# A change to a kernel

A Trainium2 kernel in raw Bass. Each change is traced through the code before it is run; then its result is given, and at the end why.

## The inputs

From the reference program:

~~~python
kernel_name = 'mk_xattn_ffn_d1_seqx_r4_282c24'
~~~

The reference program's inputs, by name, type and shape:

~~~text
x: float32 [32, 256, 256]
ctx_1024: float32 [32, 120, 256]
L0_xattn_Wq: float32 [256, 256]
L0_xattn_Wk: float32 [256, 256]
L0_xattn_Wv: float32 [256, 256]
L0_xattn_Wp: float32 [256, 256]
L0_xattn_bp: float32 [256]
L0_ffn_norm_weight: float32 [256]
L0_ffn_router_weight: float32 [16, 256]
L0_ffn_router_bias: float32 [16]
L0_ffn_fc1_weight: float32 [16, 1024, 256]
L0_ffn_fc1_bias: float32 [16, 1024]
L0_ffn_fc2_weight: float32 [16, 256, 1024]
L0_ffn_fc2_bias: float32 [16, 256]
~~~

## The kernel

This version passes the check below. Parts that the changes do not touch are left out, as marked.

~~~python
import concourse.bass as bass
from concourse import mybir
from contextlib import ExitStack
FP32 = mybir.dt.float32
FP32R = mybir.dt.float32r
BF16 = mybir.dt.bfloat16
FP16 = mybir.dt.float16
I32 = mybir.dt.int32
U32 = mybir.dt.uint32
ALU = mybir.AluOpType
ACT = mybir.ActivationFunctionType
AX = mybir.AxisListType
P = 128
B, S, D = 32, 256, 256
# ... lines 15 to 17 left out
TB = S // P
N = B * S
NT = N // P
E = 16
F = 1024
KF = F // P
CAP = N // E
NC = 8
CT = N // NC
TC = NT // NC
GT = CAP // P
EG = 4
SA, SB = 32, 16
# ... lines 31 to 39 left out
def attention_phase(nc, ctx, sem, bank, ident, L, search_consts, x, ctxT, wq, wk, wv, wp, bp, nw, rw, rb, out, xn_table):
    def sb(name, shape, dt):
        return ctx.enter_context(nc.sbuf_tensor(name, shape, dt))
    def pair(name, shape, dt):
        return [sb(f"{name}{u}", shape, dt) for u in range(2)]
# ... lines 45 to 53 left out
    X = pair("X", [P, TB, D], FP32)
# ... lines 55 to 112 left out
    pool_passed, dve_passed, sp_passed = sem("pool_passed"), sem("dve_passed"), sem("sp_passed")
# ... lines 114 to 131 left out
    block = ctx.enter_context(nc.Block())
    @block.sync
    def _(sp):
# ... lines 135 to 159 left out
        def step(i, c):
# ... lines 161 to 200 left out
            def rows():
# ... lines 202 to 243 left out
    def _(pool):
        pool.memset(ident[:, :], 0.0).then_inc(pool_const, 1)
        pool.wait_ge(pool_const, 1)
        pool.affine_select(out=ident[:, :], in_=ident[:, :], compare_op=ALU.not_equal, fill=1.0, base=0,
                           pattern=[[-1, P]], channel_multiplier=1).then_inc(pool_const, 1)
# ... lines 249 to 307 left out
    def _(act):
        act.wait_ge(pool_const, NCONST)
        act.activation(warm[:, :], minus_half[:, 0:1], ACT.Exp)
        def step(i, c):
# ... lines 312 to 325 left out
            def rows():
# ... lines 327 to 331 left out
            def maxima():
                b, u, j, live = batch(i, c, -1)
                if live:
                    act.wait_ge(nmT_done, b + 1)
                    before = batch(i, c, 0)
# ... lines 337 to 339 left out
            def queries():
                b, u, j, live = batch(i, c, -2)
                if live:
                    act.wait_ge(q_done, b + 1)
                    before = batch(i, c, -1)
# ... lines 345 to 353 left out
            def keys():
                b, u, j, live = batch(i, c, -2)
                if live:
                    act.wait_ge(k_done, b + 1)
                    before = batch(i, c, -1)
# ... lines 359 to 393 left out
    def _(dve):
# ... lines 395 to 399 left out
        def step(i, c):
            def statistics(src, bn, mv, t0, stats_a, ready):
# ... lines 402 to 404 left out
                dve.sem_inc(dve_passed, 1)
# ... lines 406 to 408 left out
            def row_sums(g):
                b, u, j, live = batch(i, c, 0)
                if live:
# ... lines 412 to 414 left out
                    dve.reciprocal(RR[:, g, :], RC[:, g, :]).then_inc(rr_ready, 1)
            def low_queries():
                b, u, j, live = batch(i, c, -2)
                if live:
                    dve.wait_ge(qh_ready, b + 1)
                    before = batch(i, c, -1)
                    if before[3]:
                        dve.wait_ge(qx_moved[before[1]], 16 * 4 * (before[2] + 1))
                    dve.tensor_tensor(QL[:, :, :], query_bank[:, :].rearrange("p (e q) -> p e q", q=S),
                                      QH[:, :, :].bitcast(FP32), ALU.subtract).then_inc(ql_ready, 1)
            def rows():
# ... lines 426 to 429 left out
            def keep_logits():
                b, u, j, live = batch(i, c, 4)
                if live:
                    dve.wait_ge(logit_done, b + 1)
                    dve.tensor_tensor(L[:, bass.ds(TB * b, TB), :],
                                      logit_bank[:, 0:TB * E].rearrange("p (t e) -> p t e", e=E),
                                      rb_sb[:, :].rearrange("p (o e) -> p o e", o=1).to_broadcast([P, TB, E]),
                                      ALU.add).then_inc(logit_ready, 1)
            def low_keys():
                b, u, j, live = batch(i, c, -3)
                if live:
                    dve.wait_ge(kh_ready, b + 1)
                    before = batch(i, c, -2)
                    if before[3]:
                        dve.wait_ge(kx_moved[before[1]], 16 * 3 * (before[2] + 1))
# ... lines 445 to 449 left out
            def row_max(q):
                b, u, j, live = batch(i, c, -1)
                if live:
# ... lines 453 to 456 left out
                    dve.tensor_reduce(NM[u][:, t, :].rearrange("p (f n e) -> p n e f", n=HN, e=HE)[:, n, :, :],
                                      smax_bank[q % 2][:, 0:4 * M].rearrange("p (e f m) -> p e f m", f=HALVES, m=M),
                                      axis=AX.X, op=ALU.max, negate=True).then_inc(max_ready, 1)
            def residual():
                b, u, j, live = batch(i, c, 1)
                if live:
# ... lines 463 to 466 left out
                    dve.tensor_tensor(X1[u][:, :, :], proj_bank[:, :].rearrange("p (t d) -> p t d", d=D), XB[u][:, :, :],
                                      ALU.add).then_inc(x1_ready, 1)
# ... lines 469 to 483 left out
    def _(pe):
        pe.wait_ge(pool_const, 2)
        pe.wait_ge(wk_loaded, 16)
        def step(i, c):
# ... lines 488 to 506 left out
            def rows():
# ... lines 508 to 664 left out
def search_constants(pool, consts, same_e, same_e_below, same_e16, zero_row):
    pool.memset(same_e[:, :], 0.0).then_inc(consts, 1)
    pool.memset(zero_row[:, :], 0.0).then_inc(consts, 1)
    n = 2
    for k in range(-(NC - 1), NC):
        pool.wait_ge(consts, n)
        pool.affine_select(out=same_e[:, :], in_=same_e[:, :], compare_op=ALU.not_equal, fill=1.0, base=k * E,
                           pattern=[[-1, P]], channel_multiplier=1).then_inc(consts, 1)
        n += 1
    pool.wait_ge(consts, n)
    pool.affine_select(out=same_e_below[:, :], in_=same_e[:, :], compare_op=ALU.is_gt, fill=0.0, base=0,
                       pattern=[[1, P]], channel_multiplier=-1).then_inc(consts, 1)
    pool.tensor_copy(same_e16[:, :], same_e[:, :]).then_inc(consts, 1)
def sum_experts(eng, tree, src, ready):
    for k, dst in enumerate(tree):
        w = E >> (k + 1)
        if k:
# ... lines 682 to 688 stand in the diff
    LP = sb("LP", [P, TC, NC * E], FP32)
# ... lines 690 to 698 stand in the diff
    count16 = sb("count16", [P, 1], FP16)
    counts = sb("counts", [P, 2], FP32)
    need = sb("need", [P, 8], FP32)
    tree = [sb(f"tree{k}", [P, NT, E >> (k + 1)], FP32) for k in range(4)]
    expl = sb("expl", [P, NT, E], FP32)
# ... lines 704 to 716 stand in the diff
        sp.dma_start(front["W1"][:, :, :], w1T[0:1, :, :].rearrange("o (k p) f -> p (o k) f", p=P)) \
            .then_inc(front["w1_loaded"], 16)
        sp.dma_start(front["W2"][:, :, :], w2T[0:1, :, :].rearrange("o (k p) d -> p (o k) d", p=P)) \
# ... lines 720 to 725 stand in the diff
        pool.tensor_tensor(expl[:, :, :], L[:, :, :], mx[:, :, :].to_broadcast([P, NT, E]), ALU.subtract) \
            .then_inc(lx_ready, 1)
        pool.wait_ge(ex_ready, 1)
        sum_experts(pool, tree, expl, sum_ready)
        for w in ("1", "2"):
            pool.wait_ge(front[f"w{w}h_ready"], 1)
            pool.tensor_tensor(front[f"W{w}L"][:, :, :], front[f"W{w}"][:, :, :], front[f"W{w}H"][:, :, :].bitcast(FP32),
                               ALU.subtract).then_inc(front[f"w{w}l_ready"], 1)
        pool.wait_ge(rsm_ready, 1)
        pool.tensor_tensor(probs[:, :, :], expl[:, :, :], rsm[:, :, :].to_broadcast([P, NT, E]), ALU.mult) \
            .then_inc(probs_ready, 1)
    @block.scalar
    def _(act):
        act.wait_ge(lx_ready, 1)
        act.activation(expl[:, :, :], expl[:, :, :], ACT.Exp).then_inc(ex_ready, 1)
        for w in ("1", "2"):
            act.wait_ge(front[f"w{w}_loaded"], 16)
            act.activation(front[f"W{w}H"][:, :, :], front[f"W{w}"][:, :, :], ACT.Copy).then_inc(front[f"w{w}h_ready"], 1)
    @block.vector
    def _(dve):
        n = [0]
        def then(ins):
            n[0] += 1
            ins.then_inc(step_dve, 1)
            dve.wait_ge(step_dve, n[0])
        dve.tensor_copy(LP[:, :, :].rearrange("p j (c e) -> p j c e", e=E),
                        L[:, :, :].rearrange("p (c j) e -> p j c e", j=TC)).then_inc(lp_ready, 1)
        dve.tensor_reduce(mx[:, :, 0], L[:, :, :], axis=AX.X, op=ALU.max).then_inc(mx_ready, 1)
# ... lines 754 to 765 left out
        base = n[0]
        def decide(turn, r):
            m = 3 * ROUNDS * turn + (base + 3 * r)
            dve.tensor_scalar(junk[:, :], LT[:, :], cand[:, :].bitcast(FP32), None, ALU.is_ge, ALU.add,
                              accum_out=count16[:, :]).then_inc(count_ready, 1)
# ... lines 771 to 773 left out
            dve.tensor_tensor(both[:, :], cand[:, :], bit[(r + 1) % 2][:, :], ALU.bitwise_xor).then_inc(step_dve, 1)
            dve.wait_ge(total_done, ROUNDS * turn + (r + 2))
            dve.tensor_scalar(missed[:, :], cnt_bank[:, 0:1], GMAX, bit[r % 2][:, :], ALU.is_lt, ALU.mult) \
                .then_inc(step_dve, 1)
            dve.wait_ge(step_dve, m + 2)
            dve.tensor_tensor(cand[:, :], both[:, :], missed[:, :], ALU.bitwise_xor).then_inc(step_dve, 1)
            dve.wait_ge(step_dve, m + 3)
# ... lines 781 to 787 left out
        dve.reciprocal(rsm[:, :, :], tree[3][:, :, :]).then_inc(rsm_ready, 1)
        thr = cand[:, :].bitcast(FP32)
        dve.tensor_scalar(gt[:, :], LT[:, :], thr, None, ALU.is_gt, ALU.add, accum_out=counts[:, 0:1]) \
            .then_inc(step_dve, 1)
        dve.tensor_scalar(eq[:, :], LT[:, :], thr, None, ALU.is_equal, ALU.add, accum_out=counts[:, 1:2]) \
            .then_inc(step_dve, 1)
        n[0] += 2
        dve.wait_ge(step_dve, n[0])
        dve.sem_inc(count_ready, 1)
        dve.wait_ge(total_done, 33)
        then(dve.tensor_copy(need[:, 0:4], cnt_bank[:, 0:4]))
        then(dve.tensor_scalar(need[:, 4:5], need[:, 0:1], -1.0, float(CAP), ALU.mult, ALU.add))
        then(dve.tensor_tensor(need[:, 5:6], need[:, 3:4], need[:, 4:5], ALU.min))
        then(dve.tensor_tensor(need[:, 6:7], need[:, 5:6], need[:, 2:3], ALU.add))
# ... lines 802 to 809 stand in the diff
        for j in range(TC):
            ins = pe.transpose(logits_t[j // 4][:, P * (j % 4):P * (j % 4 + 1)],
                               LP[:, j, :], ident[:, :])
        ins.then_inc(lt_done, 1)
        def total(turn, r):
            pe.wait_ge(count_ready, ROUNDS * turn + (r + 1))
            pe.matmul(cnt_bank[:, 0:1], same_e16[:, :], count16[:, :], start=True, stop=True).then_inc(total_done, 1)
        for r in range(32 % ROUNDS or ROUNDS):
            total(0, r)
        with pe.Fori(1, 32 // ROUNDS) as turn:
            for r in range(ROUNDS):
                total(turn, r)
# ... lines 822 to 830 stand in the diff
    return {
        "W1": sb("W1", [P, KD, F], FP32), "W2": sb("W2", [P, KF, D], FP32),
# ... lines 833 to 1008 stand in the diff
    XTH, XTL = pair("XTH", [P, KD, CAP], FP32R), pair("XTL", [P, KD, CAP], FP32R)
    HF = [sb(f"HF{n}", [P, CAP], FP32) for n in range(4)]
    HH, HL = pair("HH", [P, KF, CAP], FP32R), pair("HL", [P, KF, CAP], FP32R)
    Y0 = sb("Y0", [P, GT, D], FP32)
    C = pair("C", [P, GT, D], FP32)
# ... lines 1014 to 1029 stand in the diff
        def load_1(e):
            sp.wait_ge(w1l_ready, e)
            sp.dma_start(W1[:, :, :], w1T[bass.ds(e, 1), :, :].rearrange("o (k p) f -> p (o k) f", p=P)) \
                .then_inc(w1_loaded, 16)
        def load_2(e):
            sp.wait_ge(w2l_ready, e)
            sp.dma_start(W2[:, :, :], w2T[bass.ds(e, 1), :, :].rearrange("o (k p) d -> p (o k) d", p=P)) \
                .then_inc(w2_loaded, 16)
        def load_b(e, u, first=False):
            if not first:
                sp.wait_ge(y0_ready, e - 1)
            sp.dma_start(B2[u][:, :], b2[bass.ds(e, 1), :].to_broadcast([P, D])).then_inc(b2_loaded[u], 16)
        load_1(1)
# ... lines 1043 to 1048 stand in the diff
                load_2(2 * i + u)
# ... lines 1050 to 1069 stand in the diff
            if not first:
                pool.wait_ge(added, 16 * GT * e)
            pool.sem_inc(pool_passed, 1)
            for g in range(GT):
# ... lines 1074 to 1084 stand in the diff
        add_up(E // 2 - 2, 1, False)
        add_up(E // 2 - 1, 0, False)
        for half, ready, count in ((0, c_half, 1), (1, c_ready, E)):
            pool.wait_ge(ready, count)
            if half == 0:
                pool.wait_ge(added, 16 * GT * (E - 1))
            pool.sem_inc(pool_passed, 1)
            for g in range(2 * half, 2 * half + 2):
                pool.indirect_dma_start(out=out, in_=C[1][:, g, :], in_offset=None, compute_op=ALU.add,
                                        out_offset=bass.IndirectOffsetOnAxis(ap=IO[1][:, g:g + 1], axis=0)) \
                    .then_inc(added, 16)
# ... lines 1096 to 1108 stand in the diff
                dve.wait_ge(h_done, KF * e)
            dve.tensor_tensor(W1L[:, :, :], W1[:, :, :], W1H[:, :, :].bitcast(FP32), ALU.subtract).then_inc(w1l_ready, 1)
        def split_2(e, first=False):
# ... lines 1112 to 1115 left out
        def columns(i, u):
            e = 2 * i + u
            dve.wait_ge(xt_done, e + 1)
# ... lines 1119 to 1126 left out
        def keep_gates(i, u):
            e = 2 * i + u
            if not isinstance(e, int) or e >= 2:
                dve.wait_ge(c_ready, e - 1)
            dve.wait_ge(gates_gathered[u], 16 * GT * (i + 1))
            dve.tensor_copy(GK[u][:, :], G[u][:, :]).then_inc(gk_ready, 1)
# ... lines 1133 to 1138 left out
        def contributions(i, u, first=False):
            e = 2 * i + u
            if not first:
# ... lines 1142 to 1148 stand in the diff
                ins = dve.tensor_tensor(Y0[:, 2 * j:2 * j + 2, :], y_bank[j][:, :].rearrange("p (g d) -> p g d", d=D),
                                        B2[u][:, :].rearrange("p (o d) -> p o d", o=1).to_broadcast([P, 2, D]), ALU.add)
            ins.then_inc(y0_ready, 1)
            dve.wait_ge(y0_ready, e + 1)
            for g in range(GT):
                ins = dve.tensor_scalar(C[u][:, g, :], Y0[:, g, :], GK[u][:, g:g + 1], None, ALU.mult)
            ins.then_inc(c_ready, 1)
        def turn(i, u, ahead=True, first=False):
# ... lines 1157 to 1176 stand in the diff
        turn(1, 0, first=True)
        turn(1, 1, first=True)
        with dve.Fori(2, E // 2 - 1) as i:
            turn(i, 0)
            turn(i, 1)
        turn(E // 2 - 1, 0)
        turn(E // 2 - 1, 1, ahead=False)
        split_2(E - 1)
# ... lines 1185 to 1191 stand in the diff
            dve.tensor_tensor(Y0[:, 2 * half:2 * half + 2, :], y_bank[half][:, :].rearrange("p (g d) -> p g d", d=D),
                              B2[1][:, :].rearrange("p (o d) -> p o d", o=1).to_broadcast([P, 2, D]), ALU.add) \
                .then_inc(y0_ready, 1)
# ... lines 1195 to 1199 left out
    def _(act):
        act.wait_ge(c_loaded, 32)
        def split_1(e, first=False):
            act.wait_ge(w1_loaded, 16 * (e + 1))
            if not first:
                act.wait_ge(h_done, KF * e)
            act.activation(W1H[:, :, :], W1[:, :, :], ACT.Copy).then_inc(w1h_ready, 1)
        def split_2(e, first=False):
            act.wait_ge(w2_loaded, 16 * (e + 1))
            if not first:
                act.wait_ge(y_done, e)
            act.activation(W2H[:, :, :], W2[:, :, :], ACT.Copy).then_inc(w2h_ready, 1)
        def hidden(i, u, first):
            e = 2 * i + u
            def high(f):
                act.wait_ge(hf_ready, KF * e + (f + 1))
                act.activation(HH[u][:, f, :], HF[f % 4][:, :], ACT.Copy).then_inc(hh_ready, 1)
            for f in range(KF):
                act.wait_ge(h_done, KF * e + (f + 1))
                if not isinstance(e, int) or e > 0 or f >= 4:
                    act.wait_ge(hl_ready, KF * e + (f - 3))
                act.activation(HF[f % 4][:, :], h_bank[f % 4][:, :], ACT.Gelu,
                               bias=B1[:, bass.ds(KF * e + f, 1)]).then_inc(hf_ready, 1)
                if f == 0 and not first:
                    act.wait_ge(y_done, e - 1)
                if f:
                    high(f - 1)
            high(KF - 1)
        hidden(0, 0, True)
        split_1(1)
        hidden(0, 1, True)
        with act.Fori(1, E // 2) as i:
            for u in range(2):
                split_1(2 * i + u)
                split_2(2 * i + (u - 1))
                hidden(i, u, False)
        split_2(E - 1)
    @block.tensor
    def _(pe):
        def columns(i, u, first):
            e = 2 * i + u
            pe.wait_ge(gathered[u], 16 * GT * (i + 1))
# ... lines 1242 to 1246 left out
            ins.then_inc(xt_done, 1)
# ... lines 1248 to 1263 left out
        def down(i, u, first):
# ... lines 1265 to 1269 left out
            for g in range(GT):
                for f in range(KF):
                    w = slice(g * P, (g + 1) * P)
                    ins = three(y_bank[g // 2][:, (g % 2) * D:(g % 2 + 1) * D], HH[u][:, f, w], HL[u][:, f, w],
                                W2H[:, f, :], W2L[:, f, :], f == 0, f == KF - 1)
# ... lines 1275 to 1280 stand in the diff
        up(0, 1, False)
        columns(1, 0, False)
        down(0, 0, True)
# ... lines 1284 to 1293 left out
        up(E // 2 - 1, 1, False)
        down(E // 2 - 1, 0, False)
        down(E // 2 - 1, 1, False)
# ... lines 1297 to 1309 stand in the diff
        with ExitStack() as phase:
            attention_phase(nc, phase, sem, bank, ident, L, search_consts, x, ctxT, wq, wk, wv, wp, bp, nw, rw, rb, out, xn_table)
        with ExitStack() as routed:
# ... lines 1313 to 1323 stand in the diff
    import concourse.bacc as bacc
    from concourse.bass_utils import run_bass_kernel_spmd
    t = np.ascontiguousarray
# ... lines 1327 to 1349 left out
~~~

## The check

Each version is built for the chip and then run in the instruction-level simulator with its race detector on. The run must end, and the outputs must be finite and agree with the reference within bounds. A version can fail by a data race, a semaphore race, a deadlock, NaN or inf, wrong values, a read of memory that it has not written, or a refusal by the build. The simulator fills memory that was never written with NaN and refuses most reads of bytes that still belong to an earlier tile.

## Change 1, to the kernel above

~~~diff
--- before.py
+++ after.py
@@ -682,7 +682,7 @@
             eng.wait_ge(ready, k)
         eng.tensor_tensor(dst[:, :, :], src[:, :, 0:w], src[:, :, w:2 * w], ALU.add).then_inc(ready, 1)
         src = dst
-def search_phase(nc, ctx, sem, bank, ident, L, probs, front, w1T, b1, w2T, nw, same_e, same_e_below, same_e16, zero_row):
+def search_phase(nc, ctx, sem, bank, ident, L, probs, front, rank_table, w1T, b1, w2T, nw, same_e, same_e_below, same_e16, zero_row):
     def sb(name, shape, dt):
         return ctx.enter_context(nc.sbuf_tensor(name, shape, dt))
     LT = sb("LT", [P, CT], FP32)
@@ -690,9 +690,7 @@
     junk = sb("junk", [P, CT], FP32)
     eq = sb("eq", [P, CT], FP32)
     gt = sb("gt", [P, CT], FP32)
-    prefix = sb("prefix", [P, CT], FP32)
-    chosen = sb("chosen", [P, CT], FP32)
-    slot = sb("slot", [P, CT], FP32)
+    prefix, chosen = front["prefix"], front["chosen"]
     cand, missed, both = (sb(n, [P, 1], U32) for n in ("cand", "missed", "both"))
     bit = [sb(f"bit{u}", [P, 1], U32) for u in range(2)]
     missed_i, cand_i = (sb(n, [P, 1], I32) for n in ("missed_i", "cand_i"))
@@ -704,13 +702,12 @@
     mx, rsm = sb("mx", [P, NT, 1], FP32), sb("rsm", [P, NT, 1], FP32)
     logits_t = bank[0:2]
     cnt_bank = bank[2]
-    slots_t = bank[3:5]
     lp_ready, lt_done = sem("lp_ready"), sem("lt_done")
     step_dve, bit_ready = sem("step_dve"), sem("bit_ready")
     count_ready, total_done = sem("count_ready"), sem("total_done")
     mx_ready, lx_ready, ex_ready = sem("mx_ready"), sem("lx_ready"), sem("ex_ready")
     sum_ready, rsm_ready, probs_ready = sem("sum_ready"), sem("rsm_ready"), sem("probs_ready")
-    slot_ready = sem("slot_ready")
+    prefix_ready = sem("prefix_ready")
     block = ctx.enter_context(nc.Block())
     @block.sync
     def _(sp):
@@ -720,6 +717,8 @@
             .then_inc(front["w2_loaded"], 16)
         sp.dma_start(front["NW"][:, :], nw).then_inc(front["c_loaded"], 16)
         sp.dma_start(front["B1"][:, :], b1).then_inc(front["c_loaded"], 16)
+        sp.wait_ge(prefix_ready, 1)
+        sp.dma_start(rank_table.rearrange("(e c j) p -> c e (j p)", e=E, c=NC), prefix[:, :]).then_inc(front["ranks_stored"], 16)
     @block.gpsimd
     def _(pool):
         pool.wait_ge(mx_ready, 1)
@@ -802,8 +801,8 @@
         then(dve.tensor_tensor_scan(prefix[:, :], eq[:, :], zero_row[:, :], need[:, 3:4], ALU.add, ALU.add))
         then(dve.scalar_tensor_tensor(eq[:, :], prefix[:, :], need[:, 4:5], eq[:, :], ALU.is_le, ALU.mult))
         then(dve.tensor_tensor(chosen[:, :], gt[:, :], eq[:, :], ALU.add))
-        then(dve.tensor_tensor_scan(prefix[:, :], chosen[:, :], zero_row[:, :], need[:, 6:7], ALU.add, ALU.add))
-        dve.tensor_tensor(slot[:, :], prefix[:, :], chosen[:, :], ALU.mult).then_inc(slot_ready, 1)
+        dve.tensor_tensor_scan(prefix[:, :], chosen[:, :], zero_row[:, :], need[:, 6:7], ALU.add, ALU.add) \
+            .then_inc(prefix_ready, 1)
     @block.tensor
     def _(pe):
         pe.wait_ge(lp_ready, 1)
@@ -822,9 +821,6 @@
         pe.wait_ge(count_ready, 33)
         pe.matmul(cnt_bank[:, 0:2], same_e[:, :], counts[:, :], start=True, stop=True)
         pe.matmul(cnt_bank[:, 2:4], same_e_below[:, :], counts[:, :], start=True, stop=True).then_inc(total_done, 1)
-        pe.wait_ge(slot_ready, 1)
-        for j in range(TC):
-            ins = pe.transpose(slots_t[j // 4][:, P * (j % 4):P * (j % 4 + 1)], slot[:, P * j:P * (j + 1)], ident[:, :])
 def front_tensors(nc, ctx, sem):
     def sb(name, shape, dt):
         return ctx.enter_context(nc.sbuf_tensor(name, shape, dt))
@@ -833,176 +829,36 @@
         "W1H": sb("W1H", [P, KD, F], FP32R), "W1L": sb("W1L", [P, KD, F], FP32R),
         "W2H": sb("W2H", [P, KF, D], FP32R), "W2L": sb("W2L", [P, KF, D], FP32R),
         "B1": sb("B1", [P, E * KF], FP32), "NW": sb("NW", [P, KD], FP32),
-        "XG": [sb(f"XG{u}", [P, GT, D], FP32) for u in range(2)],
-        "G": [sb(f"G{u}", [P, GT], FP32) for u in range(2)],
         "w1_loaded": sem("w1_loaded"), "w2_loaded": sem("w2_loaded"), "c_loaded": sem("c_loaded"),
         "w1h_ready": sem("w1h_ready"), "w1l_ready": sem("w1l_ready"),
         "w2h_ready": sem("w2h_ready"), "w2l_ready": sem("w2l_ready"),
-        "ids": [sb(f"ids{g}", [P, SB // GT, 3, GT], I32) for g in range(E // EG)],
-        "gathered": [sem(f"gathered{u}") for u in range(2)], "gates_gathered": [sem(f"gates_gathered{u}") for u in range(2)],
-        "ids_moved": [sem(f"ids_moved{g}") for g in range(E // EG)],
+        "prefix": sb("prefix", [P, CT], FP32), "chosen": sb("chosen", [P, CT], FP32),
+        "ranks_stored": sem("ranks_stored"),
     }
-def slots_phase(nc, ctx, sem, bank, probs, front, idx, gate_table, xn_table):
-    def sb(name, shape, dt):
-        return ctx.enter_context(nc.sbuf_tensor(name, shape, dt))
-    def pair(name, shape, dt):
-        return [sb(f"{name}{u}", shape, dt) for u in range(2)]
-    slot_t = sb("slot_t", [P, NT, E], I32)
-    half_i = pair("half_i", [P, NT, E], I32)
-    slot_a, slot_b = sb("slot_a", [P, NT, E], BF16), sb("slot_b", [P, NT, E], BF16)
-    taken = sb("taken", [P, NT, E], FP32)
-    gates = sb("gates", [P, NT, E], FP32)
-    tree = [sb(f"gate_tree{k}", [P, NT, E >> (k + 1)], FP32) for k in range(4)]
-    no_gate, gate_sum, gate_scale = (sb(n, [P, NT, 1], FP32) for n in ("no_gate", "gate_sum", "gate_scale"))
-    p_col = sb("p_col", [P, 1], FP32)
-    e_col = sb("e_col", [P, E // EG], FP32)
-    t_val = sb("t_val", [P, NT, EG], BF16)
-    hot_a = pair("hot_a", [P, SA, NT * EG], BF16)
-    hot_b = pair("hot_b", [P, SB, NT * EG], BF16)
-    val_b = pair("val_b", [P, 2, SB, NT * EG], BF16)
-    pt = [sb(f"pt{g}", [P, 2, SB], FP32) for g in range(E // EG)]
-    scaled = [sb(f"scaled{g}", [P, 3, SB], FP32) for g in range(E // EG)]
-    ids = front["ids"]
-    slots_t = bank[3:5]
-    idx_bank = bank[5:7]
-    step_dve, consts = sem("slots_dve"), sem("slots_consts")
-    taken_ready, gate_sum_ready, gate_scale_ready = sem("taken_ready"), sem("gate_sum_ready"), sem("gate_scale_ready")
-    slot_t_ready, half_ready = sem("slot_t_ready"), sem("half_ready")
-    hot_b_ready, val_ready, hot_ready = sem("hot_b_ready"), sem("val_ready"), sem("hot_ready")
-    idx_done, ids_ready = sem("idx_done"), sem("ids_ready")
-    gates_ready, gates_stored = sem("gates_ready"), sem("gates_stored")
-    ids_moved, gathered, gates_gathered = front["ids_moved"], front["gathered"], front["gates_gathered"]
-    block = ctx.enter_context(nc.Block())
-    @block.sync
-    def _(sp):
-        sp.wait_ge(gates_ready, 1)
-        sp.dma_start(gate_table.rearrange("(p r) o -> p (r o)", p=P), gates[:, :, :].rearrange("p t e -> p (t e)")) \
-            .then_inc(gates_stored, 16)
-        for g in range(E // EG):
-            sp.wait_ge(ids_ready, 3 * (g + 1))
-            for e in range(EG):
-                sp.dma_start(idx[:, EG * g + e, :, :].rearrange("p k r -> p (k r)"),
-                             ids[g][SA * e:SA * (e + 1), :, :, :].rearrange("a q k r -> a (q k r)")) \
-                    .then_inc(ids_moved[g], 16)
-        sp.wait_ge(gates_stored, 16)
-    @block.gpsimd
-    def _(pool):
-        pool.iota(p_col[:, :], pattern=[[0, 1]], base=0, channel_multiplier=1,
-                  allow_small_or_imprecise_dtypes=True).then_inc(consts, 1)
-        pool.iota(t_val[:, :, :], pattern=[[1, NT], [0, EG]], base=0, channel_multiplier=0,
-                  allow_small_or_imprecise_dtypes=True).then_inc(consts, 1)
-        pool.wait_ge(taken_ready, 1)
-        pool.tensor_tensor(gates[:, :, :], probs[:, :, :], taken[:, :, :], ALU.mult).then_inc(taken_ready, 1)
-        pool.wait_ge(taken_ready, 2)
-        sum_experts(pool, tree, gates, gate_sum_ready)
-        pool.wait_ge(gate_scale_ready, 1)
-        pool.tensor_tensor(gates[:, :, :], probs[:, :, :], gate_scale[:, :, :].to_broadcast([P, NT, E]), ALU.mult) \
-            .then_inc(gates_ready, 1)
-        pool.wait_ge(ids_moved[0], 16 * EG)
-        for e in range(2):
-            for g in range(GT):
-                pool.indirect_dma_start(out=front["XG"][e][:, g, :], out_offset=None, in_=xn_table,
-                                        in_offset=bass.IndirectOffsetOnAxis(ap=idx[:, e, 0, g:g + 1], axis=0)) \
-                    .then_inc(gathered[e], 16)
-        pool.wait_ge(gates_stored, 16)
-        for e in range(2):
-            for g in range(GT):
-                pool.indirect_dma_start(out=front["G"][e][:, g:g + 1], out_offset=None, in_=gate_table,
-                                        in_offset=bass.IndirectOffsetOnAxis(ap=idx[:, e, 2, g:g + 1], axis=0)) \
-                    .then_inc(gates_gathered[e], 16)
-    @block.scalar
-    def _(act):
-        act.wait_ge(consts, 2)
-        for g in range(E // EG):
-            act.wait_ge(hot_b_ready, g + 1)
-            if g >= 2:
-                act.wait_ge(idx_done, g - 1)
-            act.activation(val_b[g % 2][:, 0, :, :], hot_b[g % 2][:, :, :], ACT.Copy, scale=p_col[:, :]) \
-                .then_inc(val_ready, 1)
-    @block.vector
-    def _(dve):
-        n = [0]
-        def then(ins):
-            n[0] += 1
-            ins.then_inc(step_dve, 1)
-            dve.wait_ge(step_dve, n[0])
-        for j in range(TC):
-            ins = dve.tensor_scalar(slot_t[:, j::TC, :],
-                                    slots_t[j // 4][:, P * (j % 4):P * (j % 4 + 1)].rearrange("p (c e) -> p c e", e=E),
-                                    -1.0, None, ALU.add)
-        ins.then_inc(slot_t_ready, 1)
-        dve.wait_ge(slot_t_ready, 1)
-        dve.tensor_scalar(half_i[0][:, :, :], slot_t[:, :, :], 4, None, ALU.arith_shift_right).then_inc(half_ready, 1)
-        dve.tensor_scalar(half_i[1][:, :, :], slot_t[:, :, :], SB - 1, None, ALU.bitwise_and).then_inc(half_ready, 1)
-        dve.wait_ge(half_ready, 2)
-        dve.tensor_copy(slot_a[:, :, :], half_i[0][:, :, :]).then_inc(half_ready, 1)
-        dve.tensor_copy(slot_b[:, :, :], half_i[1][:, :, :]).then_inc(half_ready, 1)
-        dve.tensor_scalar(taken[:, :, :], slot_t[:, :, :], 0.0, None, ALU.is_ge).then_inc(taken_ready, 1)
-        dve.wait_ge(half_ready, 4)
-        dve.wait_ge(consts, 2)
-        def hot(g):
-            es, w = slice(EG * g, EG * (g + 1)), g % 2
-            if g >= 2:
-                dve.wait_ge(idx_done, g - 1)
-            for b in range(SB):
-                ins = dve.tensor_scalar(hot_b[w][:, b, :].rearrange("p (t e) -> p t e", e=EG), slot_b[:, :, es], float(b),
-                                        None, ALU.is_equal)
-            ins.then_inc(hot_b_ready, 1)
-            dve.wait_ge(hot_b_ready, g + 1)
-            dve.tensor_tensor(val_b[w][:, 1, :, :], hot_b[w][:, :, :],
-                              t_val[:, :, :].rearrange("p (o t) e -> p o (t e)", o=1).to_broadcast([P, SB, NT * EG]),
-                              ALU.mult)
-            for a in range(SA):
-                ins = dve.tensor_scalar(hot_a[w][:, a, :].rearrange("p (t e) -> p t e", e=EG), slot_a[:, :, es], float(a),
-                                        None, ALU.is_equal)
-            ins.then_inc(hot_ready, 1)
-        def by_four(a):
-            return a.rearrange("p (q r) -> p q r", r=GT)
-        def finish_ids(g):
-            dve.wait_ge(idx_done, g + 1)
-            if g == 0:
-                dve.wait_ge(consts, 2 + E)
-            then(dve.tensor_copy(pt[g][:, :, :], idx_bank[g % 2][:, 0:2 * SB].rearrange("p (k b) -> p k b", k=2)))
-            dve.tensor_scalar(scaled[g][:, 0, :], pt[g][:, 0, :], float(NT), None, ALU.mult).then_inc(step_dve, 1)
-            dve.tensor_scalar(scaled[g][:, 1, :], pt[g][:, 1, :], float(P), None, ALU.mult).then_inc(step_dve, 1)
-            n[0] += 2
-            dve.wait_ge(step_dve, n[0])
-            dve.tensor_tensor(ids[g][:, :, 0, :], by_four(scaled[g][:, 0, :]), by_four(pt[g][:, 1, :]), ALU.add).then_inc(ids_ready, 1)
-            dve.tensor_tensor(ids[g][:, :, 1, :], by_four(scaled[g][:, 1, :]), by_four(pt[g][:, 0, :]), ALU.add).then_inc(ids_ready, 1)
-            then(dve.tensor_tensor(scaled[g][:, 2, :], scaled[g][:, 0, :], pt[g][:, 1, :], ALU.add))
-            dve.tensor_scalar(ids[g][:, :, 2, :], by_four(scaled[g][:, 2, :]), float(E), e_col[:, g:g + 1], ALU.mult, ALU.add) \
-                .then_inc(ids_ready, 1)
-        hot(0)
-        for e in range(EG):
-            for g in range(E // EG):
-                dve.memset(e_col[SA * e:SA * (e + 1), g:g + 1], float(EG * g + e)).then_inc(consts, 1)
-        dve.wait_ge(gate_sum_ready, 4)
-        then(dve.tensor_scalar(no_gate[:, :, :], tree[3][:, :, :], 0.0, None, ALU.is_equal))
-        then(dve.tensor_tensor(gate_sum[:, :, :], tree[3][:, :, :], no_gate[:, :, :], ALU.add))
-        dve.reciprocal(gate_scale[:, :, :], gate_sum[:, :, :]).then_inc(gate_scale_ready, 1)
-        for g in range(1, E // EG):
-            hot(g)
-            finish_ids(g - 1)
-        finish_ids(E // EG - 1)
-    @block.tensor
-    def _(pe):
-        for g in range(E // EG):
-            pe.wait_ge(hot_ready, g + 1)
-            pe.wait_ge(val_ready, g + 1)
-            if g >= 2:
-                pe.wait_ge(ids_ready, 3 * (g - 1))
-            for t in range(NT):
-                for e in range(EG):
-                    ins = pe.matmul(idx_bank[g % 2][SA * e:SA * (e + 1), 0:2 * SB], hot_a[g % 2][:, :, EG * t + e],
-                                    val_b[g % 2][:, :, :, EG * t + e], start=t == 0, stop=t == NT - 1)
-            ins.then_inc(idx_done, 1)
-def expert_phase(nc, ctx, sem, bank, ident, front, idx, gate_table, xn_table, w1T, w2T, b2, out):
+def expert_phase(nc, ctx, sem, bank, ident, probs, front, rank_table, gate_table, xn_table, w1T, w2T, b2, out):
     def sb(name, shape, dt):
         return ctx.enter_context(nc.sbuf_tensor(name, shape, dt))
     def pair(name, shape, dt):
         return [sb(f"{name}{u}", shape, dt) for u in range(2)]
     W1, W2, W1H, W1L, W2H, W2L, B1, NW = (front[n] for n in ("W1", "W2", "W1H", "W1L", "W2H", "W2L", "B1", "NW"))
-    XG, G, gathered, gates_gathered, ids_moved = (front[n] for n in ("XG", "G", "gathered", "gates_gathered", "ids_moved"))
+    prefix, chosen, ranks_stored = (front[n] for n in ("prefix", "chosen", "ranks_stored"))
+    XG, G = pair("XG", [P, GT, D], FP32), pair("G", [P, GT], FP32)
+    s_col = sb("s_col", [P, GT], FP32)
+    first_row = sb("first_row", [P, 1, E], FP32)
+    ones16 = sb("ones16", [P, P], FP16)
+    spread = sb("spread", [P, E, NC, TC], FP16)
+    ends = sb("ends", [P, E, NT], FP16)
+    below = sb("below", [P, GT, EG, NT], FP16)
+    tile_of = sb("tile_of", [P, E, GT], FP32)
+    row_f, row_of = sb("row_f", [P, E, GT], FP32), sb("row_of", [P, E + 2, GT], I32)
+    RK, RI = pair("RK", [P, GT, P], FP32), pair("RI", [P, GT], I32)
+    before = sb("before", [P, P], FP32)
+    place = pair("place", [P, GT], FP32)
+    out_row = sb("out_row", [P, E, GT], I32)
+    taken = sb("taken", [P, NT, E], FP32)
+    gates = sb("gates", [P, E, NT], FP32)
+    gate_total, no_gate, gate_sum, gate_scale = (sb(n, [P, NT, 1], FP32) for n in
+                                                 ("gate_total", "no_gate", "gate_sum", "gate_scale"))
     B2 = pair("B2", [P, D], FP32)
     II, IG, IO = pair("II", [P, GT], I32), pair("IG", [P, GT], I32), pair("IO", [P, GT], I32)
     GK = pair("GK", [P, GT], FP32)
@@ -1014,16 +870,23 @@
     xt_bank = bank[0:2]
     h_bank = bank[2:6]
     y_bank = bank[6:8]
+    ends_bank, taken_bank = bank[2:4], bank[6:8]
     b2_loaded = [sem(f"b2_loaded{u}") for u in range(2)]
     w1_loaded, w2_loaded, c_loaded = front["w1_loaded"], front["w2_loaded"], front["c_loaded"]
     w1h_ready, w1l_ready, w2h_ready, w2l_ready = (front[n] for n in ("w1h_ready", "w1l_ready", "w2h_ready", "w2l_ready"))
-    idx_ready, idx_out_ready = sem("idx_ready"), sem("idx_out_ready")
+    gathered = [sem(f"gathered{u}") for u in range(2)]
+    gates_gathered = [sem(f"gates_gathered{u}") for u in range(2)]
+    ranked = [sem(f"ranked{u}") for u in range(2)]
+    rank_consts, spread_ready, ends_done, ends_ready = (sem(n) for n in ("rank_consts", "spread_ready", "ends_done", "ends_ready"))
+    below_ready, tile_ready, row_ready = sem("below_ready"), sem("tile_ready"), sem("row_ready")
+    ri_ready, place_ready, idx_ready = sem("ri_ready"), sem("place_ready"), sem("idx_ready")
+    taken_done, gate_step, gates_ready, gates_stored = (sem(n) for n in ("taken_done", "gate_step", "gates_ready", "gates_stored"))
     xt_done, xth_ready, xt_ready = sem("xt_done"), sem("xth_ready"), sem("xt_ready")
     h_done, hf_ready, hh_ready, hl_ready = sem("h_done"), sem("hf_ready"), sem("hh_ready"), sem("hl_ready")
     y_done, y0_ready, c_ready = sem("y_done"), sem("y0_ready"), sem("c_ready")
     added, gk_ready = sem("added"), sem("gk_ready")
     y_half, c_half = sem("y_half"), sem("c_half")
-    pool_passed = sem("pool_passed_e")
+    pool_passed, dve_passed = sem("pool_passed_e"), sem("dve_passed_e")
     block = ctx.enter_context(nc.Block())
     @block.sync
     def _(sp):
@@ -1043,6 +906,9 @@
         load_b(0, 0, True)
         load_b(1, 1, True)
         load_2(1)
+        sp.wait_ge(gates_ready, 1)
+        sp.dma_start(gate_table.rearrange("(p r) o -> p (r o)", p=P), gates[:, :, :].rearrange("p e t -> p (e t)")) \
+            .then_inc(gates_stored, 16)
         with sp.Fori(1, E // 2) as i:
             for u in range(2):
                 load_1(2 * i + u)
@@ -1050,20 +916,33 @@
                 load_b(2 * i + u, u)
     @block.gpsimd
     def _(pool):
-        def gather(i, u):
+        def ranks(i, u, rows, first=False):
             e = 2 * i + u
-            pool.wait_ge(idx_ready, e - 1)
-            pool.wait_ge(xt_done, e - 1)
-            pool.wait_ge(gk_ready, e - 1)
-            pool.sem_inc(pool_passed, 1)
+            if not first:
+                pool.wait_ge(ri_ready, e - 1)
+                pool.sem_inc(pool_passed, 1)
+            for g in range(GT):
+                pool.indirect_dma_start(out=RK[u][:, g, :], out_offset=None, in_=rank_table,
+                                        in_offset=bass.IndirectOffsetOnAxis(ap=rows[:, g:g + 1], axis=0)) \
+                    .then_inc(ranked[u], 16)
+        def gather_rows(u):
             for g in range(GT):
                 pool.indirect_dma_start(out=XG[u][:, g, :], out_offset=None, in_=xn_table,
                                         in_offset=bass.IndirectOffsetOnAxis(ap=II[u][:, g:g + 1], axis=0)) \
                     .then_inc(gathered[u], 16)
+        def gather_gates(u):
             for g in range(GT):
                 pool.indirect_dma_start(out=G[u][:, g:g + 1], out_offset=None, in_=gate_table,
                                         in_offset=bass.IndirectOffsetOnAxis(ap=IG[u][:, g:g + 1], axis=0)) \
                     .then_inc(gates_gathered[u], 16)
+        def gather(i, u):
+            e = 2 * i + u
+            pool.wait_ge(idx_ready, e + 1)
+            pool.wait_ge(xt_done, e - 1)
+            pool.wait_ge(gk_ready, e - 1)
+            pool.sem_inc(pool_passed, 1)
+            gather_rows(u)
+            gather_gates(u)
         def add_up(i, u, first):
             e = 2 * i + u
             pool.wait_ge(c_ready, e + 1)
@@ -1074,11 +953,30 @@
                 pool.indirect_dma_start(out=out, in_=C[u][:, g, :], in_offset=None, compute_op=ALU.add,
                                         out_offset=bass.IndirectOffsetOnAxis(ap=IO[u][:, g:g + 1], axis=0)) \
                     .then_inc(added, 16)
+        pool.iota(s_col[:, :], pattern=[[1, GT]], base=0, channel_multiplier=GT,
+                  allow_small_or_imprecise_dtypes=True).then_inc(rank_consts, 1)
+        pool.iota(first_row[:, :, :], pattern=[[0, 1], [NT, E]], base=0, channel_multiplier=0,
+                  allow_small_or_imprecise_dtypes=True).then_inc(rank_consts, 1)
+        pool.memset(row_of[:, E:E + 2, :], 0).then_inc(rank_consts, 1)
+        pool.wait_ge(ranks_stored, 16)
+        pool.wait_ge(row_ready, 1)
+        for u in range(2):
+            ranks(0, u, row_of[:, u, :], first=True)
+        for u in range(2):
+            pool.wait_ge(idx_ready, u + 1)
+            gather_rows(u)
+        ranks(1, 0, RI[0])
+        pool.wait_ge(gates_stored, 16)
+        for u in range(2):
+            gather_gates(u)
         gather(1, 0)
+        ranks(1, 1, RI[1])
         with pool.Fori(1, E // 2 - 1) as i:
             gather(i, 1)
+            ranks(i + 1, 0, RI[0])
             add_up(i - 1, 0, False)
             gather(i + 1, 0)
+            ranks(i + 1, 1, RI[1])
             add_up(i - 1, 1, False)
         gather(E // 2 - 1, 1)
         add_up(E // 2 - 2, 0, False)
@@ -1096,13 +994,64 @@
         pool.wait_ge(added, 16 * GT * E)
     @block.vector
     def _(dve):
-        def indices(i, u, first):
+        def ends_of(g):
+            es = slice(EG * g, EG * (g + 1))
+            dve.tensor_copy(ends[:, es, :], ends_bank[g // 2][:, g % 2 * EG * NT:(g % 2 + 1) * EG * NT]
+                            .rearrange("p (e t) -> p e t", t=NT)).then_inc(ends_ready, 1)
+        def tiles(g):
+            es = slice(EG * g, EG * (g + 1))
+            dve.wait_ge(ends_ready, g + 1)
+            for r in range(GT):
+                ins = dve.tensor_scalar(below[:, r, :, :], ends[:, es, :], s_col[:, r:r + 1], None, ALU.is_le)
+            ins.then_inc(below_ready, 1)
+            dve.wait_ge(below_ready, g + 1)
+            dve.tensor_reduce(tile_of[:, es, :].rearrange("p e r -> p r e"), below[:, :, :, :], axis=AX.X, op=ALU.add) \
+                .then_inc(tile_ready, 1)
+            dve.wait_ge(tile_ready, 2 * g + 1)
+            dve.tensor_tensor(row_f[:, es, :], tile_of[:, es, :],
+                              first_row[:, :, es].rearrange("p o e -> p e o").to_broadcast([P, EG, GT]), ALU.add) \
+                .then_inc(tile_ready, 1)
+            dve.wait_ge(tile_ready, 2 * g + 2)
+            dve.tensor_copy(row_of[:, es, :], row_f[:, es, :]).then_inc(row_ready, 1)
+        def find(i, u):
             e = 2 * i + u
-            if not first:
+            dve.wait_ge(ranked[u], 16 * GT * (i + 1))
+            if not isinstance(e, int):
+                dve.sem_inc(dve_passed, 1)
+            for r in range(GT):
+                ins = dve.tensor_scalar(before[:, :], RK[u][:, r, :], s_col[:, r:r + 1], None, ALU.is_le, ALU.add,
+                                        accum_out=place[u][:, r:r + 1])
+            ins.then_inc(place_ready, 1)
+            if not isinstance(e, int) or e + 2 < E:
+                dve.tensor_copy(RI[u][:, :], row_of[:, bass.ds(e + 2, 1), :].rearrange("p o r -> p (o r)")).then_inc(ri_ready, 1)
+            if not isinstance(e, int) or e >= 2:
                 dve.wait_ge(gathered[u], 16 * GT * i)
                 dve.wait_ge(gates_gathered[u], 16 * GT * i)
-            dve.tensor_copy(II[u][:, :], idx[:, bass.ds(e, 1), 0, :].rearrange("p o g -> p (o g)"))
-            dve.tensor_copy(IG[u][:, :], idx[:, bass.ds(e, 1), 2, :].rearrange("p o g -> p (o g)")).then_inc(idx_ready, 1)
+            dve.wait_ge(place_ready, e + 1)
+            tile = tile_of[:, bass.ds(e, 1), :].rearrange("p o r -> p (o r)")
+            dve.scalar_tensor_tensor(II[u][:, :], place[u][:, :], float(NT), tile, ALU.mult, ALU.add)
+            dve.scalar_tensor_tensor(IG[u][:, :], place[u][:, :], float(E * NT),
+                                     row_f[:, bass.ds(e, 1), :].rearrange("p o r -> p (o r)"), ALU.mult, ALU.add)
+            dve.scalar_tensor_tensor(out_row[:, bass.ds(e, 1), :].rearrange("p o r -> p (o r)"), tile, float(P), place[u][:, :],
+                                     ALU.mult, ALU.add).then_inc(idx_ready, 1)
+        def gate_values():
+            dve.wait_ge(taken_done, 1)
+            for j in range(TC):
+                ins = dve.tensor_tensor(taken[:, j::TC, :],
+                                        taken_bank[j // 4][:, P * (j % 4):P * (j % 4 + 1)].rearrange("p (c e) -> p c e", e=E),
+                                        probs[:, j::TC, :], ALU.mult)
+            ins.then_inc(gate_step, 1)
+            dve.wait_ge(gate_step, 1)
+            dve.tensor_reduce(gate_total[:, :, 0], taken[:, :, :], axis=AX.X, op=ALU.add).then_inc(gate_step, 1)
+            dve.wait_ge(gate_step, 2)
+            dve.tensor_scalar(no_gate[:, :, :], gate_total[:, :, :], 0.0, None, ALU.is_equal).then_inc(gate_step, 1)
+            dve.wait_ge(gate_step, 3)
+            dve.tensor_tensor(gate_sum[:, :, :], gate_total[:, :, :], no_gate[:, :, :], ALU.add).then_inc(gate_step, 1)
+            dve.wait_ge(gate_step, 4)
+            dve.reciprocal(gate_scale[:, :, :], gate_sum[:, :, :]).then_inc(gate_step, 1)
+            dve.wait_ge(gate_step, 5)
+            dve.tensor_tensor(gates[:, :, :].rearrange("p e t -> p t e"), probs[:, :, :],
+                              gate_scale[:, :, :].to_broadcast([P, NT, E]), ALU.mult).then_inc(gates_ready, 1)
         def split_1(e, first=False):
             dve.wait_ge(w1h_ready, e + 1)
             if not first:
@@ -1142,7 +1091,8 @@
                 dve.wait_ge(added, 16 * GT * (e - 1))
             if not first or u:
                 dve.wait_ge(c_ready, e)
-            dve.tensor_copy(IO[u][:, :], idx[:, bass.ds(e, 1), 1, :].rearrange("p o g -> p (o g)"))
+            dve.wait_ge(idx_ready, e + 1)
+            dve.tensor_copy(IO[u][:, :], out_row[:, bass.ds(e, 1), :].rearrange("p o g -> p (o g)"))
             dve.wait_ge(y_done, e + 1)
             dve.wait_ge(b2_loaded[u], 16 * (i + 1))
             for j in range(2):
@@ -1157,20 +1107,33 @@
             e = 2 * i + u
             split_1(e)
             if ahead:
-                indices(i + u, 1 - u, isinstance(e, int) and e == 2)
+                find(i + u, 1 - u)
             columns(i, u)
             contributions(i - 1, u, first)
             keep_gates(i, u)
             split_2(e - 1)
             hidden(i, u)
+        dve.memset(ones16[:, :], 1.0)
+        dve.tensor_tensor(spread[:, :, :, :], ident[:, :].rearrange("p (c e o) -> p e c o", e=E, o=1).to_broadcast([P, E, NC, TC]),
+                          prefix[:, P - 1:CT:P].rearrange("p (a b j) -> p a b j", a=1, b=1).to_broadcast([P, E, NC, TC]),
+                          ALU.mult).then_inc(spread_ready, 1)
+        dve.wait_ge(rank_consts, 3)
+        dve.wait_ge(ends_done, 1)
+        ends_of(0)
+        tiles(0)
+        for g in range(1, E // EG):
+            ends_of(g)
+        for g in range(1, E // EG):
+            tiles(g)
+        find(0, 0)
+        find(0, 1)
+        gate_values()
         dve.wait_ge(c_loaded, 32)
         columns(0, 0)
-        keep_gates(0, 0)
         hidden(0, 0)
         split_1(1)
-        for g in range(E // EG):
-            dve.wait_ge(ids_moved[g], 16 * EG)
-        indices(1, 0, True)
+        keep_gates(0, 0)
+        find(1, 0)
         columns(0, 1)
         keep_gates(0, 1)
         hidden(0, 1)
@@ -1185,7 +1148,8 @@
         contributions(E // 2 - 1, 0)
         dve.wait_ge(added, 16 * GT * (E - 2))
         dve.wait_ge(c_ready, E - 1)
-        dve.tensor_copy(IO[1][:, :], idx[:, E - 1, 1, :])
+        dve.wait_ge(idx_ready, E)
+        dve.tensor_copy(IO[1][:, :], out_row[:, E - 1, :])
         dve.wait_ge(b2_loaded[1], 16 * (E // 2))
         for half, done, count in ((0, y_half, 1), (1, y_done, E)):
             dve.wait_ge(done, count)
@@ -1275,6 +1239,14 @@
                 if isinstance(e, int) and e == E - 1 and g == 1:
                     ins.then_inc(y_half, 1)
             ins.then_inc(y_done, 1)
+        pe.wait_ge(spread_ready, 1)
+        for k in range(2):
+            ins = pe.matmul(ends_bank[k][:, :], ones16[:, :],
+                            spread[:, E // 2 * k:E // 2 * (k + 1), :, :].rearrange("p e c j -> p (e c j)"), start=True, stop=True)
+        ins.then_inc(ends_done, 1)
+        for j in range(TC):
+            ins = pe.transpose(taken_bank[j // 4][:, P * (j % 4):P * (j % 4 + 1)], chosen[:, P * j:P * (j + 1)], ident[:, :])
+        ins.then_inc(taken_done, 1)
         columns(0, 0, True)
         up(0, 0, True)
         columns(0, 1, False)
@@ -1297,13 +1269,13 @@
 def program(nc, x, ctxT, wq, wk, wv, wp, bp, nw, rw, rb, w1T, b1, w2T, b2, out):
     xn_table = nc.dram_tensor("xn_table", [N, D], FP32, kind="Internal").ap()
     gate_table = nc.dram_tensor("gate_table", [N * E, 1], FP32, kind="Internal").ap()
+    rank_table = nc.dram_tensor("rank_table", [E * NT, P], FP32, kind="Internal").ap()
     with ExitStack() as ctx:
         def sem(name):
             return ctx.enter_context(nc.semaphore(name))
         bank = [ctx.enter_context(nc.psum_tensor(f"bank{n}", [P, 512], FP32)) for n in range(8)]
         ident = ctx.enter_context(nc.sbuf_tensor("ident", [P, P], FP32))
         L = ctx.enter_context(nc.sbuf_tensor("L", [P, NT, E], FP32))
-        idx = ctx.enter_context(nc.sbuf_tensor("idx", [P, E, 3, GT], I32))
         search_consts = [ctx.enter_context(nc.sbuf_tensor(name, shape, dt)) for name, shape, dt in
                          (("same_e", [P, P], FP32), ("same_e_below", [P, P], FP32), ("same_e16", [P, P], FP16),
                           ("zero_row", [P, CT], FP32))]
@@ -1313,11 +1285,9 @@
             probs = routed.enter_context(nc.sbuf_tensor("probs", [P, NT, E], FP32))
             front = front_tensors(nc, routed, sem)
             with ExitStack() as phase:
-                search_phase(nc, phase, sem, bank, ident, L, probs, front, w1T, b1, w2T, nw, *search_consts)
+                search_phase(nc, phase, sem, bank, ident, L, probs, front, rank_table, w1T, b1, w2T, nw, *search_consts)
             with ExitStack() as phase:
-                slots_phase(nc, phase, sem, bank, probs, front, idx, gate_table, xn_table)
-            with ExitStack() as phase:
-                expert_phase(nc, phase, sem, bank, ident, front, idx, gate_table, xn_table,
+                expert_phase(nc, phase, sem, bank, ident, probs, front, rank_table, gate_table, xn_table,
                              w1T, w2T, b2, out.rearrange("b s d -> (b s) d"))
 def kernel(**inputs):
     import numpy as np
~~~

### Trace

1. Diff, in order.
- `search_phase` takes `rank_table`; `prefix`, `chosen` come from `front`; `slot`, `slots_t`, `slot_ready` go; `prefix_ready` comes.
- SP stores `prefix` to `rank_table`, incrementing `ranks_stored`.
- The last scan increments `prefix_ready`; PE loses the slot transposes.
- `front_tensors` drops XG, G, ids and their semaphores.
- `slots_phase` is removed.
- `expert_phase` gains rank buffers, `ends_bank` (banks 2-3), `taken_bank` (banks 6-7) and new semaphores.
- SP stores `gates`; Pool gains `ranks` and split gathers; DVE gains `ends_of`, `tiles`, `find`, `gate_values`; IO is copied from `out_row`; PE gains two matmuls and eight transposes.
- `program` adds the DRAM table and drops `idx`.

2. Constants: N=8192, NT=64, TC=8, CT=1024, CAP=512, GT=4. `prefix` sits on partition c·16+e, column 128j+p, tile t=8c+j. The store goes to `"(e c j) p -> c e (j p)"`: partition (c,e) writes rows 64e+8c+j, 1024 contiguous elements. Counts are 8·16·1024 = 128·1024. Row = 64e+t.

3. Is `prefix` final when stored? SP waits `prefix_ready` 1 from the second scan. The earlier `prefix` reader was waited through `then`. `chosen` has its own `then`. Both live in `front`, so they outlast the search phase; nothing rewrites them. Pool waits `ranks_stored` 16 before reading DRAM.

4. Ends. `spread[p,e,c,j] = ident[p,16c+e] * prefix[p,127+128j]`. The column slice 127:1024:128 has 8 entries, giving [16,8,8]. Three free dimensions fit a three-dimensional pattern. Multiplying by an all-ones 128×128 FP16 operand sums to the one nonzero partition, so every partition receives the inclusive rank at tile end. Ranks reach at most 512, exact in FP16. Each matmul writes 8·64=512 fp32, one bank. `ones16` is memset before `spread` on the in-order DVE queue, whose later instruction signals PE.

5. `ends_of(g)`: g=0 reads bank 2 columns 0:256, g=1 256:512, g=3 bank 3 256:512. `ends_ready` reaches 1, then 4. `tiles(0)` waits 1, below 1, tile 1, tile 2; `tiles(3)` waits 4, 4, 7, 8. `below` is rewritten by the next g after `tile_ready` 2g+1 has been waited. The reduce maps [4,4,64] to [4,4], written through `"p e r -> p r e"`, into FP32. s_col = 4p+r, and `rank_consts` 3 covers both iotas and the memset.

6. Is the value right? The chosen token of slot s has rank s+1, so its tile is the number of ends ≤ s, at most 63. Its place is the number of RK entries ≤ s. II = 64·place+tile, the old `pt0*NT + pt1`. out_row = 128·tile+place. IG = 1024·place+64e+tile, and the new gate table layout is `gates[p, e, t]` at 1024p+64e+t. All three agree, and all are below 2^24.

7. Could `find` read `row_of` stale? Only Pool waits `row_ready`, at 1. find(0,0) reads row 2, find(0,1) row 3: tiles(0) wrote them, and `ranked` is issued after `row_ready` 1. find(1,0) reads row 4 from tiles(1); by then DVE has waited `place_ready` 1, posted by a later DVE instruction. find(7,0) in trip i=6 reads row 16, zeroed by the Pool memset behind `rank_consts` 3. find(7,1) has e+2=17 and skips. In bounds.

8. `find` writes `before` four times in succession without a wait. These are write after write on one strict FIFO engine; nobody reads `before`. The Trainium skill warns about same-engine read after write, and does not report trouble for this form. `place` is read after `place_ready` e+1. A detector complaint here cannot be fully excluded from the printed code.

9. Slot reuse. ranks(1,0) waits `ri_ready` 1, posted after find(0,0) read RK[0]. ranks(7,1), e=15, waits 14; find(6,1), e=13, posts the 14th. RI[u] is rewritten only after `ranked[u]` 64(i+1), when the gather that used it is done. II and IG are rewritten after `gathered[u]` and `gates_gathered[u]` 64i. The next increments on those semaphores come after `idx_ready` e+1, which follows those DVE waits; PE and keep_gates waits are covered by `xt_done` and `gk_ready` e-1. No wait can be met by a later batch.

10. Start-up. DVE stops in find(0,0) for `ranked[0]` 64; Pool has `row_ready` and issues both. `idx_ready` 1, 2 release the row gathers. `gate_values` waits `taken_done`, which PE posts before columns(0,0). SP passes `w1l_ready` 1 and `w2l_ready` 1 from the search phase (the w2 wait is printed), then `gates_ready`. Pool issues ranks(1,0) and, after `gates_stored`, the gate gathers. keep_gates(0,0) now comes after split_1(1), needing gates_gathered 64; nothing before it on DVE is wanted by Pool at that point. find(1,0) waits `ranked[0]` 128, already issued. gather(1,0) then gets `idx_ready` 3.

11. Middle and last. Pool i=1: gather(1,1) needs `idx_ready` 4 from find(1,1) in turn(1,0), which needs `ranked[1]` 128, issued just before the loop. ranks(2,0) needs `ri_ready` 3. add_up(0,0) needs `c_ready` 1. find(2,0) in turn(1,1) needs `ranked[0]` 192, present. Trip 6 issues ranks(7,0), gather(7,0), ranks(7,1); then gather(7,1) needs `idx_ready` 16 from find(7,1) in turn(7,0). No cycle. Line 1142's condition is unchanged.

12. PSUM. Banks 2-3 become `h_bank`: PE columns(0,0) waits `gathered[0]`, issued after `idx_ready` 1, after every `ends_of`. Banks 6-7 become `y_bank`: PE columns(0,1) and onwards depend on DVE work following `gate_values`, and down(0,0) comes later still. The eight transposes fill 4×128 columns per bank, and `taken_done` rides the last.

13. Gates. `taken[:, j::8, :]` is [8,16], matching "(c e)". One PSUM and one SBUF input is legal. Each of the five steps is waited; the total of zero gets 1 added, as before. SP reads after `gates_ready`.

14. Space in bytes. Global 14080 with probs; front 49152+520+8192=57864; expert: XG through below 14704, tile_of through out_row 5728, taken/gates/totals 9216, B2 to GK 2176, XTH to C 102400, sum 134224. Total 206168 against about 212,800, leaving about 6,600. Semaphores fall by about two.

15. Blocks. Expert DVE reads `prefix` written in the search block; the old code relied on the same block end between `slots_t` transposes and their reader. IO copies wait `idx_ready` e+1, final E=16, equal to the number of finds.

16. Weighing: no fault found. The riskiest new access is `h_bank` reusing the ends banks, closed by `pool.wait_ge(idx_ready, u + 1)` ahead of `gather_rows`. The residue is the repeated write of `before`. The forecast is a pass.

Verdict before the run: it passes the check (chance of passing: 82 in 100).

### Result

The version failed with a data race.

~~~text
RaceCondition: Single-core race (core 0)
WRITE(before) without proper synchronization with prior op WRITE(before) which is DVE instruction #952, but this WRITE is only synchronized with DVE instructions through #950.
Prior Instruction I-4551 : DVE TensorScalarPtr wait:S[ranked0]>=64 out=[dt.float32@before_set:[[128, 128], [1, 128]], dt.float32@place0_set:[[4, 128], [1, 1]]] in=[dt.float32@RK0_set:[[512, 128], [1, 128]], dt.float32@s_col_set:[[4, 128], [1, 1]]] op0=AluOpType.is_le reverse0=False op1=AluOpType.add reverse1=False apply_transpose=False is_tensor_scalar_addr=False is_scalar_tensor_tensor=False is_tensor_tensor_scan=False negate_second_output=False 
Current Instruction I-4552 : DVE TensorScalarPtr out=[dt.float32@before_set:[[128, 128], [1, 128]], dt.float32@place0_set+1:[[4, 128], [1, 1]]] in=[dt.float32@RK0_set+128:[[512, 128], [1, 128]], dt.float32@s_col_set+1:[[4, 128], [1, 1]]] op0=AluOpType.is_le reverse0=False op1=AluOpType.add reverse1=False apply_transpose=False is_tensor_scalar_addr=False is_scalar_tensor_tensor=False is_tensor_tensor_scan=False negate_second_output=False 
~~~

## Trying a fix

Step 8 names this fault, though it judged it harmless. I-4551 (#952) and I-4552 are `find(0, 0)` with `r` 0 and 1, both writing `before_set`; the second is synchronized only through #950. Each `r` needs its own part of `before`.

~~~diff
--- before.py
+++ after.py
@@ -853,5 +853,5 @@
     row_f, row_of = sb("row_f", [P, E, GT], FP32), sb("row_of", [P, E + 2, GT], I32)
     RK, RI = pair("RK", [P, GT, P], FP32), pair("RI", [P, GT], I32)
-    before = sb("before", [P, P], FP32)
+    before = sb("before", [P, GT, P], FP32)
     place = pair("place", [P, GT], FP32)
     out_row = sb("out_row", [P, E, GT], I32)
@@ -1020,5 +1020,5 @@
                 dve.sem_inc(dve_passed, 1)
             for r in range(GT):
-                ins = dve.tensor_scalar(before[:, :], RK[u][:, r, :], s_col[:, r:r + 1], None, ALU.is_le, ALU.add,
+                ins = dve.tensor_scalar(before[:, r, :], RK[u][:, r, :], s_col[:, r:r + 1], None, ALU.is_le, ALU.add,
                                         accum_out=place[u][:, r:r + 1])
             ins.then_inc(place_ready, 1)
~~~

The four writes of one `find` now touch disjoint parts. The next `find` rewrites them only after DVE has waited `place_ready` at e + 1, which the last of the four posts. No count changes. `before` grows by 1536 bytes per partition, against about 6,600 left. The remaining risk is a second fault that this early stop hid, perhaps in the loop or in left-out lines; a pass is the likelier outcome. Chance of passing: 80 in 100.

The patched version passed the check.

The run confirms that four disjoint slices of `before` close the refusal, and no second fault appeared; the patched version was not run on a chip. The patch cures the reported race by removing the overlap, adds no wait and keeps the whole change. Nothing reads `before`, so the patch changes no value that the kernel uses. It gives up 1536 bytes per partition. Consecutive `find` calls still share `before`, ordered by the `place_ready` wait that was already there. The printed code shows no other place to mend.

## Why change 1 failed

The deciding rule comes from the message: queue order on DVE does not order two writes of the same bytes. No wait protected these lines before the change, because the change itself brings in the loop and its scratch.

On a chip harm is not expected. `before` is not read, and the accumulators go to separate columns of `place[u]`, read after the `place_ready` wait. Only the checker objects.

The trace in hindsight. Step 8 went wrong. It saw the repeated writes of `before` and closed them with "These are write after write on one strict FIFO engine; nobody reads `before`." That answers whether the result is harmed, not whether the check accepts the pair. It then argued from the absence of a warning, which is no proof of order. It did leave a detector complaint open, and step 16 reduced the point to a residue and found no fault.

The printed code showed the discipline: `then` waits on `step_dve` after each instruction it wraps. In `gate_values` and `tiles`, the looped instructions without a wait between them write disjoint slices such as `taken[:, j::TC, :]` and `below[:, r, :, :]`. The `before` loop kept a fixed output.

On step 14's total of 206168 bytes, the repair's 1536 leave about 5,100 below about 212,800.

To carry over. When a loop adds VectorE instructions with `accum_out`, check the discarded main output as well: if every trip writes the same scratch with no wait or explicit drain between, this race detector refuses it, even where nothing reads the scratch.
